# A change to a kernel

A Trainium2 kernel in Tile for eight cores. Each change is traced through the code before it is run; then its result is given, and at the end why.

## The inputs

From the reference program:

~~~python
kernel_name = 'mk_adj_preln_d1_adj_r2_b7f4cd'
_drawn_inputs = setup_float32
def setup_float32(seed: int=0):
    np.random.seed(seed)
    _w = jnp.asarray
    def _rec_inputs():
        import jax
        import jax.numpy as jnp
        _gk = jax.random.key(0)
        x = -0.0005207 + 1.001 * jax.random.normal(jax.random.fold_in(_gk, 1), (4096, 128), jnp.float32)
        _a = jax.random.bernoulli(jax.random.fold_in(_gk, 2), 0.00195312, (4096, 4096))
        _a = jnp.logical_or(_a, jnp.swapaxes(_a, -1, -2))
        _a = jnp.logical_or(_a, jnp.eye(4096, dtype=bool))
        _af = _a.astype(jnp.float32)
        adj = _af
        return (x, adj)
    x, adj = _rec_inputs()
    def _L0_gnn_setup():
        import jax, jax.numpy as jnp
        import numpy as np
        N = 4096
        EMB = 128
        EDGE_P = 0.004
        LN_EPS = 1e-05
        def _layernorm(h, g, b):
            mu = jnp.mean(h, axis=-1, keepdims=True)
            var = jnp.mean(jnp.square(h - mu), axis=-1, keepdims=True)
            return (h - mu) * jax.lax.rsqrt(var + LN_EPS) * g + b
        key = jax.random.key(0)
        ks = jax.random.split(key, 10)
        x = jax.random.normal(ks[0], (N, EMB), dtype=jnp.float32)
        adj = (jax.random.uniform(ks[1], (N, N)) < EDGE_P).astype(jnp.float32)
        adj = jnp.fill_diagonal(adj, 1.0, inplace=False)
        s = 1.0 / np.sqrt(EMB)
        W1 = jax.random.normal(ks[2], (EMB, EMB), dtype=jnp.float32) * s
        b1 = jax.random.normal(ks[3], (EMB,), dtype=jnp.float32) * s
        W2 = jax.random.normal(ks[4], (EMB, EMB), dtype=jnp.float32) * s
        b2 = jax.random.normal(ks[5], (EMB,), dtype=jnp.float32) * s
        W3 = jax.random.normal(ks[6], (EMB, EMB), dtype=jnp.float32) * s
        b3 = jax.random.normal(ks[7], (EMB,), dtype=jnp.float32) * s
        ones = jnp.ones((EMB,), jnp.float32)
        zeros = jnp.zeros((EMB,), jnp.float32)
        return {'x': x, 'adj': adj, 'W1': W1, 'b1': b1, 'W2': W2, 'b2': b2, 'W3': W3, 'b3': b3, 'g1': ones, 'be1': zeros, 'g2': ones, 'be2': zeros, 'g3': ones, 'be3': zeros}
    _L0_gnn_all = _L0_gnn_setup()
    _L0_gnn_in = {k: v for k, v in _L0_gnn_all.items() if k in ('W1', 'b1', 'W2', 'b2', 'W3', 'b3', 'g1', 'be1', 'g2', 'be2', 'g3', 'be3')}
    del _L0_gnn_all
    return {'x': x, 'adj': adj, 'L0_gnn_W1': _L0_gnn_in['W1'], 'L0_gnn_b1': _L0_gnn_in['b1'], 'L0_gnn_W2': _L0_gnn_in['W2'], 'L0_gnn_b2': _L0_gnn_in['b2'], 'L0_gnn_W3': _L0_gnn_in['W3'], 'L0_gnn_b3': _L0_gnn_in['b3'], 'L0_gnn_g1': _L0_gnn_in['g1'], 'L0_gnn_be1': _L0_gnn_in['be1'], 'L0_gnn_g2': _L0_gnn_in['g2'], 'L0_gnn_be2': _L0_gnn_in['be2'], 'L0_gnn_g3': _L0_gnn_in['g3'], 'L0_gnn_be3': _L0_gnn_in['be3']}
def setup_float32(seed=0):
    import zlib
    import numpy as np
    out = dict(_drawn_inputs(seed))
    spreads = {'L0_gnn_g1': (1.0, 0.2),
     'L0_gnn_be1': (0.0, 0.1),
     'L0_gnn_g2': (1.0, 0.2),
     'L0_gnn_be2': (0.0, 0.1),
     'L0_gnn_g3': (1.0, 0.2),
     'L0_gnn_be3': (0.0, 0.1)}
    factors = {}
    for name, (base, spread) in spreads.items():
        noise = np.random.default_rng([zlib.crc32(name.encode()), seed]).standard_normal(out[name].shape)
        drawn = base * np.exp(spread * noise) if base else spread * noise
        out[name] = jnp.asarray(drawn.astype(out[name].dtype))
    for name, factor in factors.items():
        out[name] = (out[name] * factor).astype(out[name].dtype)
    return out
def setup_inputs():
    return {k: jnp.asarray(v).astype(jnp.bfloat16) for k, v in setup_float32(0).items()}
~~~

## The kernel

This version passes the check below.

~~~python
import concourse.bass as bass
import concourse.tile as tile
from concourse import mybir
F32 = mybir.dt.float32
BF16 = mybir.dt.bfloat16
ALU = mybir.AluOpType
ACTF = mybir.ActivationFunctionType
R = 8
NB = 4
E = 128
EPS = 1e-5
GROUPS = [list(range(8))]
CHUNKS = ((1024,) * 4, (2048, 2048), (2048, 2048), (2048, 1024, 1024))
ACT_EVAC = (0, 2, 4, 6, 8, 10, 12, 14)
ENGINES = {mybir.EngineType.PE, mybir.EngineType.DVE, mybir.EngineType.Activation, mybir.EngineType.Pool}
CORES = ("core_a", "core_b", "hbm")
def input_shard_spec():
    return {"x": (CORES, None), "adj": (CORES, None)}
def kernel(tc, ins, outs):
    nc = tc.nc
    P = "L0_gnn_"
    ins = {k: (v[:] if len(v.shape) == 1 else v[:, :]) for k, v in ins.items()}
    out = outs[0][:, :]
    adj_v = ins["adj"].rearrange("(b p) c -> b p c", b=NB)
    x_v = ins["x"].rearrange("(b p) e -> p b e", b=NB)
    with tc.sbuf_pool(name="sb", bufs=1) as sb, \
         tc.psum_pool(name="pst", bufs=3) as pst, \
         tc.psum_pool(name="psa", bufs=1) as psa, \
         tc.psum_pool(name="psm", bufs=1) as psm:
        def S(shape, dt, name):
            return sb.tile(shape, dt, name=name)
        adj_sb = [[S([128, w], BF16, f"adj{b}_{c}") for c, w in enumerate(CHUNKS[b])] for b in range(NB)]
        x_sb = S([128, NB, E], BF16, "x_sb")
        W = [S([128, E], BF16, f"w{l}") for l in range(3)]
        bb = [S([128, E], BF16, f"bb{l}") for l in range(3)]
        gcol = [S([128, 1], BF16, f"gc{l}") for l in range(2)]
        bcol = [S([128, 1], BF16, f"bc{l}") for l in range(2)]
        grow = [S([128, E], BF16, f"gr{l}") for l in range(3)]
        brow = [S([128, E], BF16, f"br{l}") for l in range(3)]
        def row(name):
            return ins[P + name].unsqueeze(0).to_broadcast([128, E])
        def col(name):
            return ins[P + name].unsqueeze(1)
        recv = [[S([128, R, E], BF16, f"rv{l}_{b}") for b in range(NB)] for l in range(3)]
        fin = [S([64, R, 2, E], BF16, f"fin{b}") for b in range(NB)]
        shared = [t[:] for r_ in recv for t in r_] + [t[:] for t in fin]
        ov = out.rearrange("(r b p q) e -> b p r q e", r=R, b=NB, q=2)
        adjT = [S([128, R * NB, 128], BF16, f"adjT{b}") for b in range(NB)]
        deg4, sqd4, dinv4, epsd4, epsdd4 = [S([128, NB], F32, n) for n in ("deg", "sqd", "dinv", "epsd", "epsdd")]
        deg, sqd, dinv, epsd, epsd2 = [[t[:, b:b + 1] for b in range(NB)] for t in (deg4, sqd4, dinv4, epsd4, epsdd4)]
        h1a = S([128, NB, E], F32, "h1")
        h1 = [h1a[:, b, :] for b in range(NB)]
        res = [None] * NB
        bd = [[None] * NB, [None] * NB]
        bed = [[None] * NB, [None] * NB]
        xo = [None] * NB
        Wf, bf = [None, None], [None, None]
        def lhs(a, r, b):
            return adjT[a][:, NB * r + b, :]
        with tc.collective(replica_groups=GROUPS, shared_outs=shared, sems=16) as cc, \
             tc.manual_schedule(engines=ENGINES):
            def exchange(dst, src, k):
                inc = cc.remote_dma_broadcast_einops(
                    dst, src, remote_sem=cc.sems[k], repeat="R p f -> S p R f")
                cc.wait_inc(cc.sems[k], inc, acquire=[dst])
            wz = S([128, 512], BF16, "wz")
            nc.vector.memset(wz[:], 0.0)
            wp = psa.tile([128, 512], F32, name="wp", tag="acc3")
            def warm_pe(n):
                for _ in range(n):
                    nc.tensor.matmul(wp[:], lhsT=wz[:, :128], rhs=wz[:], start=True, stop=True)
            idb = S([128, 128], BF16, "idb")
            nc.gpsimd.memset(idb[:], 0.0)
            nc.gpsimd.affine_select(out=idb[:], in_=idb[:], compare_op=ALU.not_equal, fill=1.0,
                                    base=0, pattern=[[-1, 128]], channel_multiplier=1)
            ones = S([128, 1], BF16, "ones")
            nc.vector.memset(ones[:], 1.0)
            epsc = S([128, 1], F32, "epsc")
            nc.vector.memset(epsc[:], EPS)
            nc.scalar.dma_start(out=x_sb[:], in_=x_v)
            nc.scalar.dma_start(out=W[0][:], in_=ins[P + "W1"])
            nc.scalar.dma_start(out=bb[0][:], in_=row("b1"))
            for b in range(NB):
                off = 0
                for t, w in zip(adj_sb[b], CHUNKS[b]):
                    nc.sync.dma_start(out=t[:], in_=adj_v[b, :, off:off + w])
                    off += w
            for l in range(2):
                nc.sync.dma_start(out=W[l + 1][:], in_=ins[P + f"W{l+2}"])
                nc.sync.dma_start(out=gcol[l][:], in_=col(f"g{l+1}"))
                nc.sync.dma_start(out=bcol[l][:], in_=col(f"be{l+1}"))
                nc.sync.dma_start(out=bb[l + 1][:], in_=row(f"b{l+2}"))
            for l in range(3):
                nc.sync.dma_start(out=grow[l][:], in_=row(f"g{l+1}"))
                nc.sync.dma_start(out=brow[l][:], in_=row(f"be{l+1}"))
            warm = S([128, 1], F32, "warm")
            nc.scalar.activation(warm[:], epsc[:], ACTF.Sqrt)
            h0 = S([128, NB, E], BF16, "h0")
            h0t = S([128, NB, 128], BF16, "h0t")
            st0 = S([128, NB, 6], F32, "st0")
            mv0 = S([128, NB, 2], F32, "mv0")
            rs0 = S([128, NB], F32, "rs0")
            def l0_stats():
                for b in range(NB):
                    nc.vector.bn_stats(st0[:, b, :], x_sb[:, b, :])
                for b in range(NB):
                    nc.vector.bn_aggr(mv0[:, b, :], st0[:, b, :])
            def l0_sqrt():
                nc.scalar.activation(rs0[:], mv0[:, :, 1], ACTF.Sqrt, bias=epsc[:])
            def l0_norm():
                nc.vector.reciprocal(rs0[:], rs0[:])
                for b in range(NB):
                    nc.vector.tensor_scalar(h0[:, b, :], x_sb[:, b, :], mv0[:, b, 0:1], rs0[:, b:b + 1],
                                            op0=ALU.subtract, op1=ALU.mult)
            def l0_t():
                pt = psa.tile([128, NB, 128], BF16, name="l0t", tag="acc0")
                for b in range(NB):
                    nc.tensor.transpose(pt[:, b, :], h0[:, b, :], idb[:])
                nc.scalar.activation(h0t[:], pt[:], ACTF.Relu)
            def l0_mm():
                pm = psa.tile([128, NB, E], F32, name="l0m", tag="acc1")
                for b in range(NB):
                    nc.tensor.matmul(pm[:, b, :], lhsT=h0t[:, b, :], rhs=W[0][:], start=True, stop=True)
                nc.vector.tensor_tensor(h1a[:], pm[:], bb[0][:].unsqueeze(1).to_broadcast([128, NB, E]), op=ALU.add)
            cen = S([128, 128], BF16, "cen")
            G, bcb = [None, None], [None, None]
            def fold_prep(l):
                gcf = S([128, 1], F32, f"gcf{l}")
                nc.vector.tensor_copy(gcf[:], gcol[l][:])
                bcb[l] = S([128, 128], BF16, f"bcb{l}")
                nc.vector.tensor_copy(bcb[l][:], bcol[l][:].to_broadcast([128, 128]))
                G[l] = S([128, E], BF16, f"G{l}")
                nc.vector.tensor_scalar(G[l][:], W[l + 1][:], gcf[:], None, op0=ALU.mult)
            def fold(l):
                pm = pst.tile([128, 2, E], F32, name="pmf", tag="u")
                nc.tensor.matmul(pm[:, 0, :], lhsT=cen[:], rhs=G[l][:], start=True, stop=True)
                nc.tensor.matmul(pm[:, 1, :], lhsT=bcb[l][:], rhs=W[l + 1][:], start=True, stop=True)
                Wf[l] = S([128, E], BF16, f"wf{l}")
                nc.vector.tensor_copy(Wf[l][:], pm[:, 0, :])
                bf[l] = S([128, E], F32, f"bf{l}")
                nc.vector.tensor_tensor(bf[l][:], pm[:, 1, :], bb[l + 1][:], op=ALU.add)
            def mk_bd(l, b):
                bd[l][b] = S([128, E], F32, f"bd{l}_{b}")
                nc.gpsimd.tensor_scalar(bd[l][b][:], bf[l][:], dinv[b], None, op0=ALU.mult)
            def mk_bed(l, b):
                bed[l][b] = S([128, E], F32, f"bed{l}_{b}")
                nc.gpsimd.tensor_scalar(bed[l][b][:], brow[l][:], sqd[b], None, op0=ALU.mult)
            def mk_xo(b):
                xo[b] = S([128, E], F32, f"xo{b}")
                nc.gpsimd.tensor_tensor(xo[b][:], x_sb[:, b, :], brow[2][:], op=ALU.add)
            def trans(k):
                b, c = divmod(k, 4)
                pt = pst.tile([128, 8, 128], BF16, name="ptr", tag="u")
                j, off = 0, 1024 * c
                while off >= CHUNKS[b][j]:
                    off -= CHUNKS[b][j]
                    j += 1
                for g in range(8):
                    nc.tensor.transpose(pt[:, g, :], adj_sb[b][j][:, off + 128 * g:off + 128 * g + 128], idb[:])
                dst = adjT[b][:, 8 * c:8 * c + 8, :]
                if k in ACT_EVAC:
                    nc.scalar.copy(dst, pt[:])
                else:
                    nc.vector.tensor_copy(dst, pt[:])
            pr = psm.tile([128, NB], F32, name="pr")
            def rows(k):
                b, c = divmod(k, 4)
                for g in range(8 * c, 8 * c + 8):
                    nc.tensor.matmul(pr[:, b:b + 1], lhsT=adjT[b][:, g, :], rhs=ones[:], start=(g == 0), stop=(g == 31))
                if c == 3:
                    nc.scalar.activation(sqd[b], pr[:, b:b + 1], ACTF.Sqrt)
                    nc.vector.reciprocal(dinv[b], sqd[b])
                    hs = S([128, E], BF16, f"hs0_{b}")
                    nc.vector.tensor_scalar(hs[:], h1[b], dinv[b], None, op0=ALU.mult)
                    exchange(recv[0][b][:], hs[:], b)
            warm_pe(6)
            l0_stats()
            for k in range(16):
                trans(k)
                if k >= 2:
                    rows(k - 2)
                if k == 0:
                    l0_sqrt()
                elif k == 1:
                    l0_norm()
                elif k == 3:
                    l0_t()
                elif k == 4:
                    l0_mm()
            def make_layer(l):
                acc = [psa.tile([128, E], F32, name=f"acc{a}", tag=f"acc{a}") for a in range(NB)]
                def agg(a, b):
                    for r in range(R):
                        nc.tensor.matmul(acc[a][:], lhsT=lhs(a, r, b), rhs=recv[l][b][:, r, :],
                                         start=(b == 0 and r == 0), stop=(b == NB - 1 and r == R - 1))
                return acc, agg
            acc, agg = make_layer(0)
            agg(0, 0)
            rows(14)
            rows(15)
            for b in range(NB):
                res[b] = S([128, E], F32, f"res0_{b}")
                nc.scalar.mul(res[b][:], h1[b], sqd[b])
            nc.vector.tensor_copy(deg4[:], pr[:])
            nc.vector.tensor_scalar(epsd4[:], deg4[:], EPS, None, op0=ALU.mult)
            nc.vector.tensor_tensor(epsdd4[:], deg4[:], epsd4[:], op=ALU.mult)
            nc.vector.tensor_scalar(cen[:], idb[:], 1.0 / E, None, op0=ALU.subtract)
            fold_prep(0)
            fold_prep(1)
            def epi_y(l, a, acc):
                y[a] = S([128, E], F32 if l == 2 else BF16, f"y{l}_{a}")
                nc.vector.scalar_tensor_tensor(y[a][:], acc[a][:], 0.0, res[a][:], op0=ALU.max, op1=ALU.add)
            def epi_stats(l, a):
                st = S([128, 6], F32, f"st{l+1}_{a}")
                mv[a] = S([128, 2], F32, f"mv{l+1}_{a}")
                rp[a] = S([128, 1], F32, f"rp{l}_{a}")
                nc.vector.bn_stats(st[:], y[a][:])
                return lambda: nc.vector.bn_aggr(mv[a][:], st[:])
            def epi_t(l, a):
                yt[a] = S([128, 128], BF16, f"yt{l}_{a}")
                pt = pst.tile([128, 128], BF16, name="pt", tag="u")
                nc.tensor.transpose(pt[:], y[a][:], idb[:])
                nc.scalar.copy(yt[a][:], pt[:])
                nc.scalar.activation(rp[a][:], mv[a][:, 1:2], ACTF.Sqrt, bias=epsd2[a], scale=deg[a])
            def epi_rcp(a):
                nc.vector.reciprocal(rp[a][:], rp[a][:])
            def epi_mm(l, a):
                pm = pst.tile([128, E], F32, name="pm", tag="u")
                nc.tensor.matmul(pm[:], lhsT=yt[a][:], rhs=Wf[l][:], start=True, stop=True)
                hs = S([128, E], BF16, f"hs{l+1}_{a}")
                nc.vector.scalar_tensor_tensor(hs[:], pm[:], rp[a][:], bd[l][a][:], op0=ALU.mult, op1=ALU.add)
                exchange(recv[l + 1][a][:], hs[:], (l + 1) * NB + a)
            def epi_res(l, a):
                ds = S([128, 1], F32, f"ds{l}_{a}")
                nc.vector.tensor_scalar(ds[:], deg[a], rp[a][:], None, op0=ALU.mult)
                nm = S([128, 1], F32, f"nm{l}_{a}")
                nc.vector.tensor_scalar(nm[:], mv[a][:, 0:1], ds[:], -1.0, op0=ALU.mult, op1=ALU.mult)
                u = S([128, E], F32, f"u{l}_{a}")
                nc.scalar.activation(u[:], y[a][:], ACTF.Identity, bias=nm[:], scale=ds[:])
                t = S([128, E], F32, f"t{l}_{a}")
                nc.gpsimd.tensor_tensor(t[:], u[:], grow[l][:], op=ALU.mult)
                res[a] = S([128, E], F32, f"res{l+1}_{a}")
                nc.gpsimd.tensor_tensor(res[a][:], t[:], bed[l][a][:], op=ALU.add)
            def out_sqrt(a):
                nc.scalar.activation(rp[a][:], mv[a][:, 1:2], ACTF.Sqrt, bias=epsd[a])
            t2 = [S([128, E], F32, f"t2_{a}") for a in range(NB)]
            def out_t(a):
                nc.vector.scalar_tensor_tensor(t2[a][:], y[a][:], mv[a][:, 0:1], grow[2][:],
                                               op0=ALU.subtract, op1=ALU.mult)
            def out_o(a):
                o = S([128, E], BF16, f"o_{a}")
                nc.vector.scalar_tensor_tensor(o[:], t2[a][:], rp[a][:], xo[a][:], op0=ALU.mult, op1=ALU.add)
                k = 3 * NB + a
                inc = 0
                for q in range(2):
                    inc += cc.remote_dma_broadcast_einops(
                        fin[a][:, :, q, :], o[q:128:2, :], remote_sem=cc.sems[k], repeat="R p f -> S p R f")
                cc.wait_inc(cc.sems[k], inc, acquire=[fin[a][:]])
                nc.sync.dma_start(out=ov[a], in_=fin[a][:])
            y, mv, rp, yt = [None] * NB, [None] * NB, [None] * NB, [None] * NB
            for l in range(2):
                if l > 0:
                    acc, agg = make_layer(l)
                for b in (0, 1):
                    for a in range(NB):
                        if l or a or b:
                            agg(a, b)
                        if l > 0 and b == 0:
                            if a == 0:
                                epi_t(l - 1, NB - 1)
                            elif a == 1:
                                epi_rcp(NB - 1)
                                epi_mm(l - 1, NB - 1)
                        if l > 0 and b == 1:
                            epi_res(l - 1, a)
                        if l == 0 and b == 1 and a in (1, 2):
                            fold(a - 1)
                if l == 0:
                    for b in range(NB):
                        mk_bd(0, b)
                for b in range(NB):
                    mk_bed(l, b)
                for a in range(NB):
                    agg(a, 2)
                    if a:
                        epi_t(l, a - 1)
                    agg(a, 3)
                    epi_y(l, a, acc)
                    if a:
                        epi_rcp(a - 1)
                    aggr = epi_stats(l, a)
                    if a:
                        epi_mm(l, a - 1)
                    aggr()
                for b in range(NB):
                    if l == 0:
                        mk_bd(1, b)
                    else:
                        mk_xo(b)
            acc, agg = make_layer(2)
            agg(0, 0)
            epi_t(1, NB - 1)
            agg(1, 0)
            epi_rcp(NB - 1)
            epi_mm(1, NB - 1)
            for a in range(NB):
                epi_res(1, a)
            agg(0, 1)
            agg(1, 1)
            agg(0, 2)
            agg(1, 2)
            agg(0, 3)
            epi_y(2, 0, acc)
            g0 = epi_stats(2, 0)
            agg(1, 3)
            g0()
            out_sqrt(0)
            epi_y(2, 1, acc)
            out_t(0)
            g1 = epi_stats(2, 1)
            epi_rcp(0)
            g1()
            out_sqrt(1)
            out_o(0)
            out_t(1)
            epi_rcp(1)
            out_o(1)
            for a in (2, 3):
                for b in range(NB):
                    agg(a, b)
                epi_y(2, a, acc)
                epi_stats(2, a)()
                out_sqrt(a)
                out_t(a)
                epi_rcp(a)
                out_o(a)
~~~

## The check

Each version is built for the chip and then run in the instruction-level simulator with its race detector on. The run must end, and the outputs must be finite and agree with the reference within bounds. A version can fail by a data race, a semaphore race, a deadlock, NaN or inf, wrong values, a read of memory that it has not written, or a refusal by the build. The simulator fills memory that was never written with NaN and refuses most reads of bytes that still belong to an earlier tile. Tile gives a tile its slot at its first write; tiles of one tag take their slots in the order in which the code first writes them, while other ready work may be reordered; a deadlock over slots is found when the kernel is built.

## Change 1, to the kernel above

~~~diff
--- before.py
+++ after.py
@@ -10,7 +10,7 @@
 E = 128
 EPS = 1e-5
 GROUPS = [list(range(8))]
-CHUNKS = ((1024,) * 4, (2048, 2048), (2048, 2048), (2048, 1024, 1024))
+CHUNKS = ((1024,) * 4,) * 4
 ACT_EVAC = (0, 2, 4, 6, 8, 10, 12, 14)
 ENGINES = {mybir.EngineType.PE, mybir.EngineType.DVE, mybir.EngineType.Activation, mybir.EngineType.Pool}
 CORES = ("core_a", "core_b", "hbm")
@@ -57,7 +57,7 @@
         Wf, bf = [None, None], [None, None]
         def lhs(a, r, b):
             return adjT[a][:, NB * r + b, :]
-        with tc.collective(replica_groups=GROUPS, shared_outs=shared, sems=16) as cc, \
+        with tc.collective(replica_groups=GROUPS, shared_outs=shared, sems=17) as cc, \
              tc.manual_schedule(engines=ENGINES):
             def exchange(dst, src, k):
                 inc = cc.remote_dma_broadcast_einops(
@@ -110,8 +110,9 @@
             def l0_norm():
                 nc.vector.reciprocal(rs0[:], rs0[:])
                 for b in range(NB):
-                    nc.vector.tensor_scalar(h0[:, b, :], x_sb[:, b, :], mv0[:, b, 0:1], rs0[:, b:b + 1],
-                                            op0=ALU.subtract, op1=ALU.mult)
+                    eng = nc.vector if b < 2 else nc.gpsimd
+                    eng.tensor_scalar(h0[:, b, :], x_sb[:, b, :], mv0[:, b, 0:1], rs0[:, b:b + 1],
+                                      op0=ALU.subtract, op1=ALU.mult)
             def l0_t():
                 pt = psa.tile([128, NB, 128], BF16, name="l0t", tag="acc0")
                 for b in range(NB):
@@ -181,11 +182,10 @@
                     rows(k - 2)
                 if k == 0:
                     l0_sqrt()
-                elif k == 1:
                     l0_norm()
-                elif k == 3:
+                elif k == 4:
                     l0_t()
-                elif k == 4:
+                elif k == 5:
                     l0_mm()
             def make_layer(l):
                 acc = [psa.tile([128, E], F32, name=f"acc{a}", tag=f"acc{a}") for a in range(NB)]
@@ -250,13 +250,18 @@
             def out_o(a):
                 o = S([128, E], BF16, f"o_{a}")
                 nc.vector.scalar_tensor_tensor(o[:], t2[a][:], rp[a][:], xo[a][:], op0=ALU.mult, op1=ALU.add)
-                k = 3 * NB + a
-                inc = 0
-                for q in range(2):
-                    inc += cc.remote_dma_broadcast_einops(
-                        fin[a][:, :, q, :], o[q:128:2, :], remote_sem=cc.sems[k], repeat="R p f -> S p R f")
-                cc.wait_inc(cc.sems[k], inc, acquire=[fin[a][:]])
-                nc.sync.dma_start(out=ov[a], in_=fin[a][:])
+                n = 2 if a == NB - 1 else 1
+                w = 64 // n
+                for h in range(n):
+                    k = 3 * NB + a + h
+                    dst = fin[a][w * h:w * h + w, :, :, :]
+                    inc = 0
+                    for q in range(2):
+                        inc += cc.remote_dma_broadcast_einops(
+                            dst[:, :, q, :], o[2 * w * h + q:2 * w * (h + 1):2, :],
+                            remote_sem=cc.sems[k], repeat="R p f -> S p R f")
+                    cc.wait_inc(cc.sems[k], inc, acquire=[dst])
+                    nc.sync.dma_start(out=ov[a, w * h:w * h + w], in_=dst)
             y, mv, rp, yt = [None] * NB, [None] * NB, [None] * NB, [None] * NB
             for l in range(2):
                 if l > 0:
~~~

### Trace

1. The diff, hunk by hunk.
   - `CHUNKS` becomes four 1024-column pieces for every `b`. It touches the `adj{b}_{c}` tiles, their loads and the index walk in `trans`.
   - `sems=16` becomes `sems=17`.
   - `l0_norm` sends `b` 2 and 3 to `nc.gpsimd`. It touches `h0`, `x_sb`, `mv0` and `rs0`.
   - The loop over `k`: `l0_norm` moves to `k == 0`, `l0_t` to `k == 4` (tag `acc0`), `l0_mm` to `k == 5` (tag `acc1`, `h1a`).
   - `out_o`: for `a == 3` the exchange and store are cut into two halves of 32 partitions, with semaphore `k = 3 * NB + a + h`.

2. `CHUNKS`. Each `b` holds 4 × 1024 bf16 columns, 8192 bytes per partition, as before, so SBUF does not grow. The loads step `off` through 0, 1024, 2048, 3072. In `trans(0)`, `off = 0` and `j = 0`. In `trans(6)`, b = 1, c = 2, `off = 2048`; two subtractions give `j = 2`, `off = 0`. In `trans(15)`, b = 3, c = 3, `off = 3072` gives `j = 3`, `off = 0`. The last slice is 896:1024, inside the tile. The names `adj1_2`, `adj1_3` and so on are written by the loads in the same `zip`. This hunk holds.

3. Semaphores. Layer exchanges use `b` for 0..3 and `(l + 1) * NB + a` for 4..11. The output uses 12, 13, 14 for a = 0, 1, 2, then 15 and 16 for a = 3. The highest index is 16, and 17 semaphores hold 0..16. No index is shared, so no half can satisfy the other half's wait.

4. `l0_norm` on GpSimd. Operands `x_sb` (bf16), `mv0` and `rs0` (both F32 `[128, 1]` scalars) and `h0` (bf16) all lie in SBUF. The Trainium skill's PSUM page bars GpSimd from PSUM only, and none is touched. Is `rs0` ready? `nc.vector.reciprocal(rs0[:], rs0[:])` precedes the loop in code, and the tile dependency carries a wait from Vector to Pool. `mv0` comes from `l0_stats`, before the loop. The four `h0` slices are disjoint, and `l0_t` reads them later in code. Closed by those dependencies.

5. `l0_norm` at `k == 0`. The order is `trans(0)`, `l0_sqrt()`, `l0_norm()`. `rs0` is written by the activation before the reciprocal. Nothing there is read early.

6. `l0_t` at `k == 4`. The tile `l0t` with tag `acc0` is written after `trans(4)` and `rows(2)`. The next user of `acc0` is `acc[0]` in `make_layer(0)`, after the loop. `h0t` is written by the Relu activation before `l0_mm` at `k == 5`. That pair keeps its order.

7. `l0_mm` at `k == 5`. It is the only writer of `h1a`: `nc.vector.tensor_tensor(h1a[:], pm[:], ...)`. Who reads it first? `h1[b]` is `h1a[:, b, :]`, read in `rows` when `c == 3` by `nc.vector.tensor_scalar(hs[:], h1[b], dinv[b], None, op0=ALU.mult)`. The body of the loop is `trans(k)`, then `rows(k - 2)` for `k >= 2`, and only then the `if`/`elif` chain.

8. The trips by hand.
   - k = 2: `rows(0)`, c = 0, no read of `h1`.
   - k = 3: `rows(1)`, c = 1, none.
   - k = 4: `rows(2)`, c = 2, none; then `l0_t()`.
   - k = 5: `trans(5)`; `rows(3)`, where `divmod(3, 4)` is (0, 3), so c == 3. It issues the Sqrt, the reciprocal and the `hs0_0` multiply reading `h1a[:, 0, :]`. Only after this does `l0_mm()` run.
   - k = 9: `rows(7)`, b = 1, reads `h1[1]`, now written. The same holds at k = 13 for b = 2, and for `rows(15)` after the loop.

   In the old order `l0_mm` ran at k = 4, one trip before `rows(3)`.

9. Could a dependency or the scheduler save the read at k = 5? Dependencies follow the order in which the code issues accesses, so a later write becomes a write after a read, never the source of the earlier read. Both instructions are also on the Vector engine, which the skill describes as strict FIFO, and that engine is in `ENGINES` under `manual_schedule`. `h1a` has no other write: no memset, load or copy names it. The tile has not even had its first write when it is read.

10. `out_o`. For a < 3, n = 1 and w = 64: `dst` is the whole `fin[a]`, and `o[q:128:2]` has 64 rows, as before. For a = 3, w = 32. Half h = 0 takes `o[0:64:2]` and `o[1:64:2]` into partitions 0..31. Half h = 1 takes `o[64:128:2]` and `o[65:128:2]` into 32..63. Each slice has 32 rows, and row 2p + q lands at partition p, matching `(p q)` with `q=2`. The store `ov[a, w * h:w * h + w]` picks the same p range and has the shape of `dst`, [32, R, 2, E]. Each half waits for its own two broadcasts before its store. This closes.

11. Weighing. The adjacency split, the semaphore count, the Pool operands and the halved output all hold up. The moved `l0_mm` does not: at k = 5 `rows(3)` consumes `h1a[:, 0, :]` before any instruction has written it, on every core and every schedule. The first failure should be a read of never-written memory. NaN spreading through `hs0_0` would be the later sight of the same fault.

Verdict before the run: it reads memory that it has not written, or goes out of bounds (chance of passing: 2 in 100).

### Result

The version read memory that it had not written, or went out of bounds.

~~~text
concourse.bass_interp.WorkerFailure: Worker process crashed during simulation: 1 (exit code 1), 2 (exit code 1), 3 (exit code 1), 4 (exit code 1), 5 (exit code 1), 6 (exit code 1), 7 (exit code 1), 8 (exit code 1)
Worker 1 raised RuntimeError: Attempt to read data for sbuf tensor h1_164 (id: 64) accessed memory that's uninitialized
(The other workers' errors are in this exception's `raised`, and on stderr.)
~~~

## Trying a fix

Steps 7 and 8 found this fault. The message's `h1_164` is the tile `h1a`, created under the name "h1"; worker 1's read is the `hs0_0` multiply in `rows(3)` at k = 5. The repair needs `l0_mm()` ahead of that call; trip 5 can stay.

~~~diff
--- before.py
+++ after.py
@@ -179,4 +179,6 @@
             for k in range(16):
                 trans(k)
+                if k == 5:
+                    l0_mm()
                 if k >= 2:
                     rows(k - 2)
@@ -186,6 +188,4 @@
                 elif k == 4:
                     l0_t()
-                elif k == 5:
-                    l0_mm()
             def make_layer(l):
                 acc = [psa.tile([128, E], F32, name=f"acc{a}", tag=f"acc{a}") for a in range(NB)]
~~~

`l0_t` fills `h0t` in trip 4, and `l0_mm` now writes all of `h1a` in trip 5 before `rows(3)` reads it. No tile or bank is added, and the next user of `acc1` is still `make_layer(0)`. The remaining risk lies in what the first fault hid: the GpSimd half of `l0_norm`, and the two halves of `fin[3]` on semaphores 15 and 16. Both recount cleanly, so a pass is likely. Chance of passing: 90 in 100.

The patched version passed the check.

The pass, in the simulator and not on a chip, confirms that `l0_mm()` ahead of `rows(3)` in trip 5 is enough; it does not prove the Pool half of `l0_norm` or the split of `fin[3]` alone. The patch cures the fault. It keeps all of change 1's trips and gives up nothing of it. Calling `l0_mm()` right after `l0_t()` at `k == 4` would also restore the order.

## Why change 1 failed

The rule is this: dependencies follow the order in which the code issues accesses, so a write issued later cannot feed an earlier read. Before change 1, `l0_mm` at `k == 4` protected these lines, one trip ahead of `rows(3)`.

A chip would be harmed too (not run): `hs0_0` would be made from whatever SBUF held and broadcast to all eight cores as layer 0 input.

The trace in hindsight. The forecast before the run of change 1 was right, by the right cause. Steps 7 to 9 decided it, and they hold. The recounts agree: 8192 bytes per `b` for the adjacency pieces, semaphore indices up to 16 out of 17, `rows(7)` at k = 9, `rows(11)` at k = 13, and 32 rows in each strided slice of `o` for a = 3. The patched version keeps the four 1024-column pieces, the Pool half of `l0_norm`, the seventeenth semaphore, the split output and the later trips of `l0_t` and `l0_mm`. Its pass supports steps 2 to 6 and 10 as far as the check goes; it settles nothing about the chip.

To carry over. When a producer is moved to a later trip of an unrolled software-pipelined loop, list for that trip the order of calls in the body, and find the trip in which the first consumer reads the buffer, counting its lag such as `k - 2`.
